# A change to a kernel

A Trainium2 kernel in raw Bass. Each change is traced through the code before it is run; then its result is given, and at the end why.

## The inputs

From the reference program:

~~~python
kernel_name = 'mk_conv_attn_hybrid_d4_conv_nchw128_r2_2c6f0f'
~~~

The reference program's inputs, by name, type and shape:

~~~text
x: float32 [8, 64, 32, 32]
L0_conv_w_theta: float32 [32, 64]
L0_conv_w_phi: float32 [32, 64]
L0_conv_w_g: float32 [32, 64]
L0_conv_w_last: float32 [64, 32]
L1_conv_w_d: float32 [64, 64, 9]
L1_conv_b_d: float32 [64]
L1_conv_w_u: float32 [64, 64, 9]
L1_conv_b_u: float32 [64]
L1_conv_w_r: float32 [64, 64, 9]
L1_conv_b_r: float32 [64]
L1_conv_w_l: float32 [64, 64, 9]
L1_conv_b_l: float32 [64]
L2_attn_Wq: float32 [512, 64]
L2_attn_Wk: float32 [512, 64]
L2_attn_Wv: float32 [512, 64]
L2_attn_Wu: float32 [64, 512]
L2_attn_bu: float32 [64]
L2_ffn_sigma: float32 [16]
L2_ffn_phi: float32 [2048, 16]
L2_ffn_M_u: float32 [4, 3, 64, 64]
L2_ffn_M_phi_plus: float32 [4, 16, 64, 64]
L2_ffn_M_phi_minus: float32 [4, 16, 64, 64]
L2_ffn_log_weights: float32 [4]
L2_ffn_gumbel: float32 [4]
L3_attn_Wq: float32 [64, 64]
L3_attn_bq: float32 [64]
L3_attn_Wk: float32 [64, 64]
L3_attn_bk: float32 [64]
L3_attn_Wv: float32 [64, 64]
L3_attn_bv: float32 [64]
L3_attn_Wo: float32 [64, 64]
L3_attn_bo: float32 [64]
L3_ffn_gate_w: float32 [32, 64]
L3_ffn_gate_b: float32 [32]
L3_ffn_weight1: float32 [32, 65, 256]
L3_ffn_weight2: float32 [32, 257, 64]
~~~

## The kernel

This version passes the check below. Parts that the changes do not touch are left out, as marked.

~~~python
import numpy as np
from contextlib import ExitStack
import concourse.bass as bass
from concourse import mybir
from concourse.alu_op_type import AluOpType as ALU
F32 = mybir.dt.float32
BF16 = mybir.dt.bfloat16
F16 = mybir.dt.float16
ACT = mybir.ActivationFunctionType
AX = mybir.AxisListType
ds = bass.ds
B, C, H, W = 8, 64, 32, 32
T = H * W
P = 2 * C
G = B // 2
HALF = (slice(0, C), slice(C, P))
BANK = 512
# ... lines 18 to 26 left out
    def sb(name, shape, dt=F32):
        return ctx.enter_context(nc.sbuf_tensor(name, shape, dt))
# ... lines 29 to 33 left out
def setup_stage(nc, m, ins):
    WARM = 24
    with ExitStack() as ctx:
        sb, pb, sem = open_pools(nc, ctx)
        w_in, ident_ok, zeroed, const_ok, warm = sem("w_in"), sem("ident_ok"), sem("pads_zeroed"), sem("const_ok"), sem("warmed")
        warm_ps = pb("warm_ps", [P, P])
        with nc.Block() as block:
# ... lines 41 to 55 left out
            def _(pe):
                pe.wait_ge(ident_ok, 1)
                for n in range(WARM):
                    mm = nc.tensor.matmul(warm_ps[:, :], m.ident[:, :], m.ident[:, :], start=True, stop=True)
                mm.then_inc(warm, 1)
            @block.gpsimd
            def _(pool):
                nc.gpsimd.memset(m.ident[:, :], 0.0).then_inc(zeroed, 1)
                nc.gpsimd.memset(m.average[:, :], 0.0).then_inc(zeroed, 1)
                pool.wait_ge(zeroed, 2)
                nc.gpsimd.affine_select(out=m.ident[:, :], in_=m.ident[:, :], compare_op=ALU.not_equal, fill=1.0,
# ... lines 67 to 71 left out
            def _(dve):
# ... lines 73 to 77 left out
                nc.vector.tensor_tensor(m.centre[:, :], m.ident[:, :], m.average[:, :], ALU.subtract)
                nc.vector.tensor_copy(m.ident_bf[:, :], m.ident[:, :])
CB = C // 2
QUAD = 4
NQ = B // QUAD
def nonlocal_stage(nc, m, extra):
# ... lines 84 to 89 left out
    with ExitStack() as ctx:
        sb, pb, sem = open_pools(nc, ctx)
# ... lines 92 to 120 left out
        def rows_of(im):
            return slice(im * CB, (im + 1) * CB)
# ... lines 123 to 127 left out
        with nc.Block() as block:
# ... lines 129 to 152 left out
            def _(pe):
                for p in range(2):
                    mm = nc.tensor.matmul(ps[2][HALF[p], 0:3 * CB], m.w_proj[:, :], m.ident[0:3 * CB, 0:3 * CB], start=True, stop=True)
                mm.then_inc(wt_ok, 1)
                for im in range(QUAD):
                    mm = nc.tensor.matmul(ps[3][rows_of(im), 0:C], m.w_last[:, :], m.ident[0:C, 0:C], start=True, stop=True)
# ... lines 159 to 170 left out
                def values():
                    pe.wait_ge(q_act, 3)
                    pe.wait_ge(q_dve, 5)
                    for half in range(2):
                        for g in (2 * half, 2 * half + 1):
                            for k in range(NB):
                                mm = nc.tensor.matmul(ps[2 + half][:, (g % 2) * BANK + k * C:(g % 2) * BANK + (k + 1) * C], m.x[:, g, k * P:(k + 1) * P],
# ... lines 178 to 201 left out
                def score_t(u):
                    q, c, k = u // (NH * NB), u // NB % NH, u % NB
                    out = [ring[(2 * u + im // 2) % 3][:, (im % 2) * BANK:(im % 2 + 1) * BANK] for im in range(QUAD)]
                    def shifted(pair, start):
                        for im in (2 * pair, 2 * pair + 1):
                            some = slice(im * CB, im * CB + 3)
                            mm = nc.tensor.matmul(out[im], ones[some, :], shift_t[q][some, c * BANK:(c + 1) * BANK], start=start, stop=not start)
# ... lines 209 to 251 left out
                def turn_scale(w):
# ... lines 253 to 255 left out
                    for k in range(NB // NH):
                        mm = nc.tensor.matmul(o_ps[:, k * P:(k + 1) * P], wide[:, q, c * NB // NH + k, :, :].rearrange("p i c -> p (i c)"), m.ident[:, :],
# ... lines 258 to 315 left out
            def _(dve):
# ... lines 317 to 338 left out
                def scale(q):
# ... lines 340 to 342 left out
                    nc.vector.tensor_copy(wide[:, q, :, :, :].rearrange("p k i c -> p (k i) c"),
                                          inv.rearrange("p k i -> p (k i)").to_broadcast([P, NB * QUAD, CB])).then_inc(wide_ok, 1)
# ... lines 345 to 404 left out
def conv_passes(nc, m, lines, first, tag, extra, beside=None):
    LINES = H
    FWD, BWD = LINES - 1, LINES - 2
    with ExitStack() as ctx:
        sb, pb, sem = open_pools(nc, ctx)
# ... lines 410 to 423 left out
        with nc.Block() as block:
            @block.tensor
            def _(pe):
                if beside is not None:
                    beside.tensor_first(pe)
                for n in range(1, FWD + BWD + 1):
# ... lines 430 to 438 left out
                    nc.tensor.matmul(conv[odd], m.ident[:, :], added[n % AHEAD][:, :, :], start=True, stop=False)
# ... lines 440 to 568 left out
def layernorm_stage(nc, m, out_piece, tag, extra=None, by_token=None):
# ... lines 570 to 572 left out
    with ExitStack() as ctx:
        sb, pb, sem = open_pools(nc, ctx)
# ... lines 575 to 583 left out
        with nc.Block() as block:
            @block.tensor
            def _(pe):
# ... lines 587 to 595 left out
                for u in range(N):
# ... lines 597 to 601 left out
                    for j in range(TP):
                        mm = nc.tensor.transpose(back[u % 2][:, j * P:(j + 1) * P], scaled_piece(u)[:, 2 * j:2 * j + 2, :].rearrange("p a c -> p (a c)"), m.ident[:, :])
# ... lines 604 to 619 left out
            def _(dve):
                for u in range(N + 1):
# ... lines 622 to 624 left out
                    if u:
# ... lines 626 to 630 left out
                        nc.vector.tensor_tensor(scaled_piece(u - 1), centred[(u - 1) % (AHEAD + 1)][:, :, :],
                                                inv[:, u - 1, :].to_broadcast([P, 2 * TP, C]), ALU.mult).then_inc(scaled_ok, 1)
# ... lines 633 to 636 left out
WINDOW = 32
CHUNK = 128
SUB = 16
NW = CHUNK // SUB
KEYS = WINDOW + SUB
# ... lines 642 to 645 left out
PER_UNIT = BANK // CHUNK
EARLY = 6
def swap_copies(nc, m, pool, units, done, ready=None):
# ... lines 649 to 656 left out
    for u in units:
        if ready is not None:
            pool.wait_ge(ready, u + 1)
        some = slice(u * PER_UNIT, (u + 1) * PER_UNIT)
        for p in range(2):
            link(nc.gpsimd.tensor_copy(m.swapped[HALF[1 - p], some, WINDOW:PIECE], m.pieces[HALF[p], some, WINDOW:PIECE]))
# ... lines 663 to 681 left out
def window_attention_stage(nc, m, phi_rows):
    NT = 2 * 2 * NW // 2
    LAST = CHUNKS - 1
    SECOND = EARLY * PER_UNIT
    LONG = C + KEYS
    RING = 3
    with ExitStack() as ctx:
        sb, pb, sem = open_pools(nc, ctx)
        queries = sb("queries", [P, 2, NW, HP, SUB])
        xt = [sb(f"win_xt{k}", [P, 4, P]) for k in range(RING)]
        before = sb("win_before", [WINDOW, P])
        shifted = sb("shifted", [P, NT, KEYS])
        probs = sb("win_probs", [P, NT, C])
        probs_t = sb("win_probs_t", [P, 2, 2, 2, P])
        heads_t = sb("win_heads_t", [P, 2, 2, 4, HP, SUB])
        rmax, rsum, rinv = (sb(n, [P, NT]) for n in ("win_max", "win_sum", "win_inv"))
        q_ps = pb("q_ps", [P, 2, HP, CHUNK])
        s_ps = pb("s_ps", [P, 2, BANK])
        t_ps = pb("t_ps", [P, 2, 2, 2, P])
        z_ps = pb("z_ps", [P, 2, 2, 4, HP, SUB])
        o_ps = z_ps[:, 0, 0, 0:2, :, :].rearrange("p j h n -> p (j h n)")
        scored = s_ps[:, :, 0:NW * KEYS].rearrange("p r (v n) -> p r v n", n=KEYS)
        (padded, q_ok, q_act, q_dve, s_ok, cleared, sub_ok, p_ok, pt_ok, pt_act, pt_dve, z_ok, max_ok, sum_ok, inv_ok, n_ok,
         zt_c, o_ok, o_c) = (sem("w_" + n) for n in (
             "padded", "queries", "queries_act", "queries_dve", "scores", "before_cleared", "shifted", "probs", "probs_turned", "pt_act", "pt_dve",
             "heads", "max", "sum", "inv", "normed", "heads_taken", "out", "added"))
        xt_in = [sem(f"w_xt_in{k}") for k in range(RING)]
        MOVES = 6
        def image(p, half):
            return m.pieces if p == half else m.swapped
        def loops(i, d=0):
            return 0 <= i + d <= LAST
        def corners(row):
            return row.rearrange("p (v t k) -> p v t k", t=KEYS // SUB, k=SUB)[:, :, 0::2, :]
        with nc.Block() as block:
            @block.sync
            def _(sp):
                sp.wait_ge(cleared, 1)
                for i in range(CHUNKS):
                    if i in TABLES_AT:
                        hankel_load(m, phi_rows, sp, TABLES_AT.index(i))
                    if i >= RING:
                        sp.wait_ge(z_ok, i - RING + 1)
                    for t in range(4):
                        old = max(WINDOW - t * SUB, 0)
                        if old:
                            src = m.normed[CHUNK - old:CHUNK, i - 1, :] if i % PER_PAIR else before[0:old, :]
                            sp.dma_start(xt[i % RING][0:old, t, :], src).then_inc(xt_in[i % RING], 16)
                        first = t * SUB + old - WINDOW
                        sp.dma_start(xt[i % RING][old:LONG, t, :], m.normed[first:first + LONG - old, i, :]).then_inc(xt_in[i % RING], 16)
            @block.gpsimd
            def _(pool):
                nc.gpsimd.memset(before[:, :], 0.0).then_inc(cleared, 1)
                nc.gpsimd.memset(probs[:, :, KEYS:C], 0.0).then_inc(padded, 1)
                for i in range(CHUNKS):
                    if i == 1:
                        pool.wait_ge(n_ok, 1)
                        swap_copies(nc, m, pool, range(EARLY, 2 * G), m.swapped_early)
                    pool.wait_ge(inv_ok, i + 1)
                    whole = probs[:, :, 0:KEYS]
                    nc.gpsimd.tensor_tensor(whole, whole, rinv[:, :].to_broadcast([P, NT, KEYS]), ALU.mult).then_inc(n_ok, 1)
            @block.tensor
            def _(pe):
                def query(i):
                    if i:
                        pe.wait_ge(q_dve, i)
                        pe.wait_ge(q_act, i)
                    for n in range(HP):
                        for p in range(2):
                            mm = nc.tensor.matmul(q_ps[:, p, n, :], m.win_qk[HALF[p], n, :], m.pieces[HALF[p], i, WINDOW:PIECE], start=True, stop=True)
                    mm.then_inc(q_ok, 1)
                def scores(i):
                    if i == SECOND:
                        pe.wait_ge(m.swap_ok, m.swapped_early + 6)
                    pe.wait_ge(q_act, i + 1)
# ... lines 757 to 764 stand in the diff
                                for c in range(2):
                                    for r in range(2):
                                        j = 4 * high + 2 * jj + c
                                        mm = nc.tensor.matmul(scored[HALF[c], r, 4 * p + 2 * jj + high, :], queries[HALF[r], p, j, :, :].rearrange("p h n -> p (h n)"),
                                                              image(p, r)[HALF[r], i, j * SUB:j * SUB + KEYS], start=False, stop=True, skip_group_check=True)
                    mm.then_inc(s_ok, 1)
                def turn_probs(i):
                    pe.wait_ge(n_ok, i + 1)
                    if i:
                        pe.wait_ge(pt_act, i)
                        pe.wait_ge(pt_dve, i)
                    else:
                        pe.wait_ge(padded, 1)
                    for r in range(2):
                        for p in range(2):
                            for jj in range(2):
                                v = 8 * r + 4 * p + 2 * jj
                                mm = nc.tensor.transpose(t_ps[:, r, p, jj, :], probs[:, v:v + 2, :].rearrange("p a n -> p (a n)"), m.ident[:, :])
                    mm.then_inc(pt_ok, 1)
                def output(i):
                    pe.wait_ge(zt_c, i + 1)
                    for n in range(HP):
                        for p in range(2):
                            mm = nc.tensor.matmul(o_ps[HALF[p], :], m.win_vo[:, n, :], heads_t[:, :, p, :, n, :],
                                                  start=(n == 0), stop=(n == HP - 1), skip_group_check=True)
                    mm.then_inc(o_ok, 1)
                def attend(i):
                    pe.wait_ge(pt_act, i + 1)
                    pe.wait_ge(pt_dve, i + 1)
                    pe.wait_ge(xt_in[i % RING], 16 * MOVES * (i // RING + 1))
                    if i:
                        pe.wait_ge(o_c, i)
                    for p in range(2):
                        for t in range(4):
                            for high in range(2):
                                rows = slice(high * C, high * C + KEYS)
                                for r in range(2):
                                    mm = nc.tensor.matmul(z_ps[HALF[r], high, p, t, :, :].rearrange("p h n -> p (h n)"), xt[i % RING][rows, t, p * C:(p + 1) * C],
                                                          probs_t[rows, r, p, t // 2, (t % 2) * C:(t % 2 + 1) * C], start=True, stop=True)
                    mm.then_inc(z_ok, 1)
                def body(i):
                    if loops(i, 1):
                        scores(i + 1)
                    if loops(i, -1):
                        output(i - 1)
                    turn_probs(i)
                    if loops(i, 2):
                        query(i + 2)
                    attend(i)
                query(0)
                scores(0)
                query(1)
                for i in range(CHUNKS):
                    body(i)
                output(LAST)
            @block.scalar
            def _(act):
                def take_queries(i):
# ... lines 823 to 825 left out
                    nc.scalar.activation(queries[:, 0, :, :, :], q_ps[:, 0, :, :].rearrange("p h (j n) -> p j h n", j=NW), ACT.Copy).then_inc(q_act, 1)
                def exps(i):
# ... lines 828 to 830 left out
                    nc.scalar.activation(probs[:, :, 0:KEYS], shifted[:, :, :], ACT.Exp).then_inc(p_ok, 1)
# ... lines 832 to 853 left out
            def _(dve):
                def take_queries(i):
# ... lines 856 to 858 left out
                    nc.vector.tensor_copy(queries[:, 1, :, :, :], q_ps[:, 1, :, :].rearrange("p h (j n) -> p j h n", j=NW)).then_inc(q_dve, 1)
# ... lines 860 to 862 left out
                def shift(i):
# ... lines 864 to 866 left out
                    for r in range(2):
                        some = slice(r * NT // 2, (r + 1) * NT // 2)
                        nc.vector.tensor_tensor(shifted[:, some, :], scored[:, r, :, :], rmax[:, some].to_broadcast([P, NT // 2, KEYS]), ALU.subtract).then_inc(sub_ok, 1)
                def sums(i):
# ... lines 871 to 873 left out
                    nc.vector.tensor_reduce(rsum[:, :], probs[:, :, 0:KEYS], axis=AX.X, op=ALU.add).then_inc(sum_ok, 1)
# ... lines 875 to 879 left out
                def add(i):
                    dve.wait_ge(o_ok, i + 1)
                    x = m.x_flat[:, i * CHUNK:(i + 1) * CHUNK]
                    nc.vector.scalar_tensor_tensor(out=x, in0=o_ps, scalar=m.win_bias[:, 0:1], in1=x, op0=ALU.add, op1=ALU.add).then_inc(o_c, 1)
# ... lines 884 to 903 left out
FILTERS = 16
SCALES = 4
# ... lines 906 to 925 left out
def spectral_stage(nc, m, phi_rows):
    KP = FILTERS // 2
    SETS = SPANS + 1
    PARTS = ((0, 1), (2, 3), (4,))
    TURN_AT = (2, 4, 6)
    UNITS = G * KP * 2
    with ExitStack() as ctx:
        sb, pb, sem = open_pools(nc, ctx)
# ... lines 934 to 953 left out
        def out_of(lo, cnt, par):
            half, first = lo // (T // 2), lo % (T // 2) // 2
            return o_ps[HALF[par], half, :, first:first + cnt // 2]
# ... lines 957 to 960 left out
        def tokens(g, piece, part):
            some = PARTS[part]
            return ut[g % 2][:, piece, :, some[0]:some[-1] + 1, :, :]
# ... lines 964 to 971 left out
        with nc.Block() as block:
            @block.sync
            def _(sp):
                for g in range(G):
                    for part in range(2):
                        sp.wait_ge(ut_c, len(PARTS) * g + part + 1)
                        some = slice(PARTS[part][0], PARTS[part][-1] + 1)
                        for half in range(2):
                            for piece in range(PIECES16):
                                sp.dma_start(late[g % 2][HALF[half], piece, :, some, :, :], ut[g % 2][HALF[1], piece, :, some, :, :]).then_inc(late_in[g % 2], 16)
# ... lines 982 to 1012 left out
            def _(pe):
                def turn(g, part):
# ... lines 1015 to 1017 left out
                    for n, s in enumerate(PARTS[part]):
                        for par in range(2):
                            src = u if s < SPANS else du
                            first = (SPAN * (SPANS - 1 - s) if s < SPANS else 0) + 1 - par
                            mm = nc.tensor.transpose(turned(g, part)[:, :, n, par, :], src[:, first:first + SPAN - 1:2], m.ident[:, :])
                    mm.then_inc(ut_ok, 1)
                def product(out, g, j, b, s, table, lo, first, last):
                    for n, (hu, hf) in enumerate(PRODUCTS):
                        for a in range(2):
                            mm = nc.tensor.matmul(out[HALF[a], :, :], ut[g % 2][:, hu, b, s, a, :],
                                                  table[:, hf, 2 * j:2 * j + 2, lo + 1 - a:lo + 1 - a + SPAN],
                                                  start=first and n == 0, stop=last and n == len(PRODUCTS) - 1, skip_group_check=True)
                    return mm
                def first_block(out, g, j, b, s, opens):
                    some = slice(2 * j, 2 * j + 2)
                    if b == 0 and j == 0 and s == 0:
                        pe.wait_ge(late_in[g % 2], 128 * (g // 2 + 1))
                    for piece in range(PIECES16):
                        for a in range(2):
                            nc.tensor.matmul(out[HALF[a], :, 0:P + a], late[g % 2][:, piece, b, s, a, :],
                                             m.hankel[:, 0, some, 1 - a:CORNER], start=opens and piece == 0, stop=piece == 1, skip_group_check=True)
                    for n, (hu, hf) in enumerate(PRODUCTS):
                        for a in range(2):
                            mm = nc.tensor.matmul(out[HALF[a], :, P + a:SPAN], ut[g % 2][:, hu, b, s, a, :],
                                                  m.hankel[:, hf, some, CORNER:CORNER + P - a], start=False, stop=n == len(PRODUCTS) - 1, skip_group_check=True)
# ... lines 1043 to 1076 left out
                def autoregressive(g):
# ... lines 1078 to 1083 left out
                    for late in range(2):
                        for seg, (lo, cnt) in enumerate(SEGMENTS):
                            for par in range(2):
                                first = (0 if late else AR - 1) + lo + par
                                bank = (lo // (T // 2), par)
                                mm = nc.tensor.matmul(out_of(lo, cnt, par), ar[:, SCALES - 1 - seg, late, :],
                                                      apart[:, :, first:first + cnt - 1:2], start=bank not in opened, stop=False, skip_group_check=True)
                                opened.add(bank)
                    mm.then_inc(ar_ok, 1)
                def mix(g, j, some):
                    for n in range(2):
                        for seg in some:
                            lo, cnt = SEGMENTS[seg]
                            for table, sums in ((m.mix_hi, sums_hi), (m.mix_lo, sums_hi), (m.mix_hi, sums_lo)):
                                for par in range(2):
                                    mm = nc.tensor.matmul(out_of(lo, cnt, par), table[:, 2 * j + n, SCALES - 1 - seg, par, :],
                                                          sums[:, n, :, par, lo // 2:(lo + cnt) // 2], start=False, stop=False, skip_group_check=True)
# ... lines 1101 to 1191 left out
def linear_attention_stage(nc, m, ins):
# ... lines 1193 to 1196 left out
    with ExitStack() as ctx:
        sb, pb, sem = open_pools(nc, ctx)
# ... lines 1199 to 1207 left out
        s_ps = [pb(f"lin_sps{k}", [P, BANK]) for k in range(2)]
# ... lines 1209 to 1213 left out
        with nc.Block() as block:
# ... lines 1215 to 1218 left out
            def _(pe):
# ... lines 1220 to 1225 left out
                def sum_up(u):
# ... lines 1227 to 1230 left out
                    for t in range(HT4):
                        mm = nc.tensor.matmul(s_ps[g % 2][:, 0:P + 1], kv[u % 2][:, t, 0:P], kv[u % 2][:, t, P:2 * P + 1],
# ... lines 1233 to 1248 left out
                for g in range(G):
                    pe.wait_ge(pq_ok, g + 1)
                    pe.wait_ge(s_c, G)
                    for half in HALVES:
                        if g and half == 0:
                            pe.wait_ge(o_c, 2 * g)
                        for t in range(HT4):
                            tile = half * HT4 + t
                            mm = nc.tensor.matmul(big[half][:, t, 0:P + NH], q_e[g % 2][:, tile * P:(tile + 1) * P], sums[:, g, :], start=True, stop=True)
# ... lines 1258 to 1260 left out
                    for n, half in enumerate(HALVES):
# ... lines 1262 to 1264 left out
                        for t in range(HT4):
                            mm = nc.tensor.transpose(s_ps[half][:, t * P:(t + 1) * P], heads[:, half * HT4 + t, :], m.ident[:, :])
# ... lines 1267 to 1279 left out
            def _(act):
# ... lines 1281 to 1294 left out
                for g in range(G):
                    if g + 1 < G:
                        exp_queries(g + 1)
                    for n, half in enumerate(HALVES):
# ... lines 1299 to 1301 left out
                        nc.scalar.copy(heads_t[:, half * BANK:(half + 1) * BANK], s_ps[half][:, :]).then_inc(t_c, 1)
# ... lines 1303 to 1305 left out
            def _(dve):
                def take_keys(u):
# ... lines 1308 to 1310 left out
                    nc.vector.tensor_tensor(kv[u % 2][:, :, 0:2 * P], big[u % 2][:, :, :],
                                            m.lin_rows[:, :, :].rearrange("p a (b c) -> p b (a c)", b=1).to_broadcast([P, HT4, 2 * P]), ALU.add).then_inc(kv_c, 1)
# ... lines 1313 to 1316 left out
                def mask(g):
                    dve.wait_ge(s_ok, 2 * g + 2)
                    nc.vector.tensor_tensor(sums[:, g, 0:P], s_ps[g % 2][:, 0:P], m.lin_mask[:, :], ALU.mult).then_inc(ksum, 1)
                    nc.vector.tensor_scalar(sums[:, g, P:P + NH], m.lin_mask[:, ::HEAD_DIM], s_ps[g % 2][:, P:P + 1], None, ALU.mult).then_inc(s_c, 1)
# ... lines 1321 to 1325 left out
                for u in range(UNITS):
# ... lines 1327 to 1329 left out
                    if u and u % 2 == 0:
                        mask(u // 2 - 1)
                phi_queries(0)
                mask(G - 1)
                for g in range(G):
                    for n, half in enumerate(HALVES):
                        part = inv[:, half * HT4:(half + 1) * HT4, :]
                        dve.wait_ge(v_ok, 2 * g + n + 1)
                        nc.vector.tensor_scalar(part, big[half][:, :, P:P + NH], m.eps[:, 0:1], None, ALU.add).then_inc(d_ok, 1)
# ... lines 1339 to 1343 left out
                        nc.vector.tensor_tensor(heads[:, half * HT4:(half + 1) * HT4, :].rearrange("p t (h d) -> p t h d", d=HEAD_DIM),
                                                big[half][:, :, 0:P].rearrange("p t (h d) -> p t h d", d=HEAD_DIM),
                                                part.to_broadcast([P, HT4, NH, HEAD_DIM]), ALU.mult).then_inc(h_ok, 1)
# ... lines 1347 to 1361 left out
def expert_stage(nc, m, ins, out):
    with ExitStack() as ctx:
        sb, pb, sem = open_pools(nc, ctx)
# ... lines 1365 to 1392 left out
        with nc.Block() as block:
# ... lines 1394 to 1408 left out
            def _(pe):
                for p in range(2):
                    mm = nc.tensor.transpose(a_ps[0:C, p * EXPERTS:(p + 1) * EXPERTS], (m.gate, m.ex_b2)[p][:, :], m.ident[0:EXPERTS, 0:EXPERTS])
                mm.then_inc(g_t, 1)
                for n in range(G * 2):
                    g, half = n // 2, n % 2
# ... lines 1415 to 1423 left out
                    for t in range(4):
                        mm = nc.tensor.transpose(t_ps[n % 2][:, t * P:(t + 1) * P], m.normed[:, g * 8 + half * 4 + t, :], m.ident[:, :])
                    mm.then_inc(x_t, 1)
                pe.wait_ge(x_c, 2 * G)
                for q in range(QUADS):
                    pe.wait_ge(keep_ok, q + 1)
                    for half in range(2):
                        if q:
                            pe.wait_ge(k_c, half + 1)
                        for t in range(4):
                            tile = half * 4 + t
                            mm = nc.tensor.transpose(t_ps[half][:, t * P:(t + 1) * P], kept[q][:, tile * P:(tile + 1) * P], m.ident[:, :])
# ... lines 1436 to 1443 left out
                for q in range(GROUPS):
                    for e in range(STRIPS):
                        mm = nc.tensor.matmul(h_ps[q // 4][e * STRIP:(e + 1) * STRIP, q % 4, :], pooled[:, q * STRIPS + e, :], m.ex_w1[:, q * STRIPS + e, :],
                                              start=True, stop=True, skip_group_check=True)
                    if q % 4 == 3:
                        mm.then_inc(h_ok, 1)
                for n in range(GROUPS // 2):
# ... lines 1451 to 1453 left out
                    for k in range(4):
                        mm = nc.tensor.transpose(t_ps[n % 2][:, k * P:(k + 1) * P], hidden[:, 2 * n + k // 2, (k % 2) * P:(k % 2 + 1) * P], m.ident[:, :])
                    mm.then_inc(ht_ok, 1)
                pe.wait_ge(ht_c, GROUPS // 2)
                for e in range(0, EXPERTS, 2):
                    for t in range(HT):
                        for p in range(2):
                            mm = nc.tensor.matmul(b_ps[HALF[p], e // 2 * B:(e // 2 + 1) * B], m.ex_w2[:, e + p, t, :],
                                                  hidden_t[:, (e + p) // STRIPS, t, (e + p) % STRIPS, :], start=(t == 0), stop=(t == HT - 1), skip_group_check=True)
                mm.then_inc(m_ok, 1)
                pe.wait_ge(m_c, 2)
                for q in range(QUADS):
                    mm = nc.tensor.transpose(a_ps[:, q * C:(q + 1) * C], made[:, 4 * q:4 * q + 4, :].rearrange("c b e -> c (b e)"), m.ident[0:C, 0:C])
# ... lines 1467 to 1476 left out
            def _(act):
# ... lines 1478 to 1481 left out
                for n in range(2 * G):
                    g, half = n // 2, n % 2
# ... lines 1484 to 1486 left out
                    nc.scalar.copy(xt[:, g, half * 4:half * 4 + 4, :], t_ps[n % 2][:, :].rearrange("p (t c) -> p t c", c=P)).then_inc(x_c, 1)
                for q in range(QUADS):
                    for half in range(2):
                        act.wait_ge(k_t, 2 * q + half + 1)
                        nc.scalar.copy(kept_t[q][:, half * 4:half * 4 + 4, :], t_ps[half][:, :].rearrange("p (t c) -> p t c", c=P)).then_inc(k_c, 1)
# ... lines 1492 to 1497 left out
                for b in range(B):
                    if b % 4 >= 2:
                        rows = slice((b % 4) * EXPERTS, (b % 4 + 1) * EXPERTS)
                        nc.scalar.copy(spread[rows, b // 2, (b % 2) * C:(b % 2 + 1) * C], a_ps[rows, (b // 4) * C:(b // 4 + 1) * C]).then_inc(s_ca, 1)
            @block.vector
            def _(dve):
# ... lines 1504 to 1539 left out
                for p in range(2):
                    nc.vector.tensor_tensor(made[:, :, p::2].rearrange("c b e -> c e b"), b_ps[HALF[p], 0:B * EXPERTS // 2].rearrange("c (e b) -> c e b", b=B),
                                            b2_t[:, p::2].to_broadcast([C, EXPERTS // 2, B]), ALU.add).then_inc(m_c, 1)
                dve.wait_ge(s_t, 1)
                for b in range(B):
                    if b % 4 < 2:
                        rows = slice((b % 4) * EXPERTS, (b % 4 + 1) * EXPERTS)
# ... lines 1547 to 1562 left out
    sb, pb, sem = open_pools(nc, ctx)
# ... lines 1564 to 1571 left out
def weight_loads(m, raw, ins, sp):
# ... lines 1573 to 1576 left out
    def row(name, n):
        return ins[name].rearrange("(a c) -> a c", a=1).to_broadcast([P, n])
# ... lines 1579 to 1589 left out
    for p in range(2):
        cols = slice(p * C, (p + 1) * C)
        load(m.win_bias[HALF[p], 0:1], column("L2_attn_bu"))
# ... lines 1593 to 1608 left out
class LateWeights:
    def __init__(self, nc, m, raw, phi_rows, ctx):
        sb, pb, sem = open_pools(nc, ctx)
# ... lines 1612 to 1614 left out
        self.mask = sb("win_mask", [SUB, KEYS])
# ... lines 1616 to 1625 left out
        (self.edges, self.pad_ok, self.turned_ok, self.taken, self.phi_ok, self.t_ok, self.t_c, self.qk_ok, self.qk_c, self.vo_ok, self.sig_ok,
         self.row_ok, self.exp_ok, self.step, self.pstep, self.diag_ok, self.gain_ok, self.mk, self.rows_out, self.pick_ok) = (sem("ws_" + n) for n in (
# ... lines 1628 to 1639 left out
    def turn_taps(self, n, some):
        for s in some:
            for po in range(2):
                first = 2 * s - po + 1
                mm = self.nc.tensor.transpose(self.turned[:, s, po, :], self.padded[:, n, first:first + 2, :].rearrange("o t i -> o (t i)"), self.m.ident[0:C, 0:C])
# ... lines 1645 to 1655 left out
    def tensor(self, pe, n):
        nc, m, raw = self.nc, self.m, self.raw
        if n in (1, 2):
            for k in range(4 * (n - 1), 4 * n):
                mm = nc.tensor.transpose(self.phi_ps[:, k * P:(k + 1) * P], raw.phi[:, k, :], m.ident[:, :])
            if n == 2:
                mm.then_inc(self.phi_ok, 1)
        if n in (3, 4):
            for h in range(4 * (n - 3), 4 * (n - 2)):
                mm = nc.tensor.transpose(self.wut_ps[0:C, h, :], raw.wu[:, h * C:(h + 1) * C], m.ident[0:C, 0:C])
# ... lines 1666 to 1729 left out
    def vector(self, dve, n):
# ... lines 1731 to 1750 left out
        if n == 6:
            dve.wait_ge(self.pstep, 5)
            nc.vector.tensor_scalar(self.phi_n[:, :], self.phi_ps[:, :], size[:, 2:3], None, ALU.mult).then_inc(self.pstep, 1)
        if n == 7:
            dve.wait_ge(self.pstep, 6)
            nc.vector.tensor_copy(self.phi_t[:, 0, SPAN:SPAN + NEAR], self.phi_n[:, 0:NEAR]).then_inc(self.row_ok, 1)
        if n == 8:
            dve.wait_ge(self.row_ok, 2)
            nc.vector.tensor_tensor(self.phi_t[:, 1, SPAN:SPAN + NEAR], self.phi_n[:, 0:NEAR], self.phi_t[:, 0, SPAN:SPAN + NEAR], ALU.subtract).then_inc(self.row_ok, 1)
        if n == 9:
            dve.wait_ge(self.sig_ok, 2)
            nc.vector.tensor_tensor(size[:, 3:4], size[:, 0:1], raw.sigma[:, 0:1], ALU.mult).then_inc(self.pstep, 1)
            dve.wait_ge(self.pstep, 7)
            nc.vector.tensor_scalar(self.diag[:, :], m.ident[0:FILTERS, 0:FILTERS], size[:, 3:4], None, ALU.mult).then_inc(self.diag_ok, 1)
        if n == 10:
            dve.wait_ge(self.t_ok, 1)
            nc.vector.tensor_copy(self.wut[:, :, :], self.wut_ps[0:C, :, :]).then_inc(self.t_c, 1)
        if n == 11:
            dve.wait_ge(self.qk_ok, 1)
            nc.vector.tensor_scalar(m.win_qk[:, :, :].rearrange("p n c -> p (n c)"), self.qk_ps[:, :, :].rearrange("p h c -> p (h c)"), C ** -0.5, None, ALU.mult).then_inc(self.qk_c, 1)
        if n == 12:
            dve.wait_ge(self.exp_ok, 1)
            nc.vector.reciprocal(col[:, 2:3], col[:, 1:2]).then_inc(self.step, 1)
            dve.wait_ge(self.step, 3)
            nc.vector.tensor_scalar(m.soft[:, :], m.soft[:, :], col[:, 2:3], None, ALU.mult).then_inc(self.step, 1)
            dve.wait_ge(self.step, 4)
            nc.vector.tensor_reduce(m.best[:, :], m.soft[:, :], axis=AX.X, op=ALU.max).then_inc(self.pick_ok, 1)
        if n in (17, 18):
            r = n - 17
            dve.wait_ge(self.vo_ok, 1)
            nc.vector.tensor_copy(m.win_vo[HALF[r], :, :], self.vo_ps[HALF[r], r::2, :])
        if n == 15:
            dve.wait_ge(self.gain_ok, 1)
            nc.vector.tensor_copy(m.gain[:, :], self.gain_ps[:, 0, 0:FILTERS]).then_inc(self.pick_ok, 1)
    def stores(self, block):
        @block.sync
        def _(sp):
            sp.wait_ge(self.row_ok, 3)
            sp.dma_start(self.phi_rows[:, :, 0:SPAN + NEAR], self.phi_t[:, :, 0:SPAN + NEAR]).then_inc(self.rows_out, 16)
            sp.wait_ge(self.both_ok, 3)
            sp.dma_start(self.phi_rows[:, :, SPAN + NEAR:PHI_ROW], self.phi_t[:, :, SPAN + NEAR:PHI_ROW]).then_inc(self.rows_out, 16)
            sp.wait_ge(self.rows_out, 32)
    def masks(self, pool):
        nc, m, mask, mk = self.nc, self.m, self.mask, self.mk
        blocks = m.lin_mask[:, :].rearrange("p (h d) -> p h d", d=HEAD_DIM)
        nc.gpsimd.memset(m.lin_mask[:, :], 1.0).then_inc(mk, 1)
        nc.gpsimd.memset(mask[:, :], 0.0).then_inc(mk, 1)
        pool.wait_ge(mk, 2)
        nc.gpsimd.affine_select(out=blocks, in_=blocks, compare_op=ALU.is_ge, fill=0.0, base=0,
                                pattern=[[-HEAD_DIM, P // HEAD_DIM], [0, HEAD_DIM]], channel_multiplier=1).then_inc(mk, 1)
        pool.wait_ge(mk, 3)
        nc.gpsimd.affine_select(out=blocks, in_=blocks, compare_op=ALU.is_ge, fill=0.0, base=HEAD_DIM - 1,
                                pattern=[[HEAD_DIM, P // HEAD_DIM], [0, HEAD_DIM]], channel_multiplier=-1).then_inc(mk, 1)
        pool.wait_ge(mk, 4)
        nc.gpsimd.affine_select(out=mask[:, :], in_=mask[:, :], compare_op=ALU.is_ge, fill=MASKED, base=-1,
                                pattern=[[1, KEYS]], channel_multiplier=-1).then_inc(mk, 1)
        pool.wait_ge(mk, 5)
# ... lines 1808 to 1816 stand in the diff
        nc.gpsimd.tensor_tensor(both[:, :], self.phi_n[:, 0:NEAR], self.phi_n[:, SPAN:T], ALU.add).then_inc(self.both_ok, 1)
        pool.wait_ge(self.both_ok, 1)
        nc.gpsimd.tensor_copy(phi_t[:, 0, far], both[:, :]).then_inc(self.both_ok, 1)
        pool.wait_ge(self.both_ok, 2)
        nc.gpsimd.tensor_tensor(phi_t[:, 1, far], both[:, :], phi_t[:, 0, far], ALU.subtract).then_inc(self.both_ok, 1)
def spectral_mixing(nc, m, block, step, weights):
    @block.gpsimd
    def _(pool):
        done = [0]
        def link(ins_):
            done[0] += 1
            ins_.then_inc(step, 1)
            pool.wait_ge(step, done[0])
        weights.masks(pool)
        weights.both_parts(pool)
        pool.wait_ge(weights.pick_ok, 1)
        pick, free, shares, gains = m.pick[:, 0, :], m.pick[:, 1, :], m.pick[:, 2:4, :], m.gains
        link(nc.gpsimd.tensor_scalar(pick, m.soft[:, :], m.best[:, :], None, ALU.is_equal))
        link(nc.gpsimd.tensor_scalar(free, pick, -1.0, 1.0, ALU.mult, ALU.add))
        for i in range(1, SCALES):
            for j in range(i):
                link(nc.gpsimd.tensor_tensor(pick[:, i:i + 1], pick[:, i:i + 1], free[:, j:j + 1], ALU.mult))
        link(nc.gpsimd.tensor_tensor(pick, pick, m.soft[:, :], ALU.subtract))
        link(nc.gpsimd.tensor_tensor(shares[:, 0, :], pick, m.soft[:, :], ALU.add))
        link(nc.gpsimd.tensor_scalar(shares[HALF[0], 1, :], shares[HALF[0], 0, :], 1.0, None, ALU.mult))
        link(nc.gpsimd.tensor_scalar(shares[HALF[1], 1, :], shares[HALF[1], 0, :], -1.0, None, ALU.mult))
        pool.wait_ge(weights.pick_ok, 2)
        for i in range(SCALES):
            for sign in range(2):
                link(nc.gpsimd.tensor_scalar(gains[:, sign, i, :], m.gain[:, :], shares[:, sign, i:i + 1], None, ALU.mult))
            link(nc.gpsimd.tensor_scalar(m.ar[:, i, :], m.ar[:, i, :], shares[:, 0, i:i + 1], None, ALU.mult))
            if i:
                link(nc.gpsimd.tensor_tensor(m.ar[:, i, :], m.ar[:, i, :], m.ar[:, i - 1, :], ALU.add))
        pool.wait_ge(m.mats_in, 64)
        for sign, mats in ((0, m.plus), (1, m.minus)):
            for i in range(SCALES):
                by_filter = mats[:, i, :].rearrange("p (k e) -> p k e", e=C)
                link(nc.gpsimd.tensor_tensor(by_filter, by_filter, gains[:, sign, i, :].to_broadcast([P, FILTERS, C]), ALU.mult))
                if i:
                    link(nc.gpsimd.tensor_tensor(mats[:, i, :], mats[:, i, :], mats[:, i - 1, :], ALU.add))
class MixPieces:
    def __init__(self, nc, m, ctx):
        sb, pb, sem = open_pools(nc, ctx)
        self.nc, self.m = nc, m
        self.sizes = sb("mix_sizes", [P, 2 * SCALES])
        self.col, self.cell, self.ones = sb("mix_col", [P, 1]), sb("mix_cell", [1, 1]), sb("mix_ones", [1, P])
        self.scale = sb("mix_up", [P, 1])
        self.table = [sb(f"mix_table{k}", [P, FILTERS * C]) for k in range(2)]
        self.row_ps, self.bound_ps = pb("mix_row_ps", [1, P]), pb("mix_bound_ps", [P, 1])
        self.edge_ok = sem("mp_edge_tokens")
        (self.ones_ok, self.size_ok, self.col_ok, self.row_ok, self.cell_ok, self.bound_ok, self.down_ok, self.scale_ok, self.made) = (sem("mp_" + n) for n in (
            "ones", "sizes", "column", "row", "cell", "bound", "scale_down", "scale_up", "pool_step"))
    def scalar_first(self, act):
        pass
    def tensor_first(self, pe):
        pass
    def taps_ready(self, pe, n, fwd):
# ... lines 1874 to 1886 left out
            nc.vector.tensor_reduce(self.col[:, :], self.sizes[:, :], axis=AX.X, op=ALU.max).then_inc(self.col_ok, 1)
        if n == 11:
            dve.wait_ge(self.row_ok, 1)
            nc.vector.tensor_reduce(self.cell[:, :], self.row_ps[:, :], axis=AX.X, op=ALU.max).then_inc(self.cell_ok, 1)
        if n == 13:
            dve.wait_ge(self.bound_ok, 1)
            nc.vector.tensor_scalar(m.mix_down[:, :], self.bound_ps[:, :], 1.0 / MIX_SIZE, TINY, ALU.mult, ALU.max).then_inc(self.down_ok, 1)
        if n == 14:
            dve.wait_ge(self.down_ok, 1)
            nc.vector.reciprocal(self.scale[:, :], m.mix_down[:, :]).then_inc(self.scale_ok, 1)
    def tensor(self, pe, n):
        nc, m = self.nc, self.m
        if n == 10:
            pe.wait_ge(self.col_ok, 1)
            nc.tensor.matmul(self.row_ps[:, :], self.col[:, :], m.ident[:, :], start=True, stop=True).then_inc(self.row_ok, 1)
        if n == 12:
            pe.wait_ge(self.cell_ok, 1)
            pe.wait_ge(self.ones_ok, 1)
            nc.tensor.matmul(self.bound_ps[:, :], self.ones[:, :], self.cell[:, :], start=True, stop=True).then_inc(self.bound_ok, 1)
    def pool(self, pool):
        nc, m, done = self.nc, self.m, [0]
        def link(ins_):
            done[0] += 1
            ins_.then_inc(self.made, 1)
            pool.wait_ge(self.made, done[0])
        pool.wait_ge(self.scale_ok, 1)
        ar = m.ar[:, :, :].rearrange("p i k -> p (i k)")
        link(nc.gpsimd.tensor_scalar(ar, ar, self.scale[:, 0:1], None, ALU.mult))
        for i in range(SCALES):
            for mats in (m.plus, m.minus):
                link(nc.gpsimd.tensor_scalar(mats[:, i, :], mats[:, i, :], self.scale[:, 0:1], None, ALU.mult))
            for par, op in ((0, ALU.add), (1, ALU.subtract)):
                whole = self.table[par][:, :].rearrange("p (k e) -> p k e", e=C)
                link(nc.gpsimd.tensor_tensor(self.table[par][:, :], m.plus[:, i, :], m.minus[:, i, :], op))
                link(nc.gpsimd.tensor_copy(m.mix_hi[:, :, i, par, :], whole))
                link(nc.gpsimd.tensor_tensor(m.mix_lo[:, :, i, par, :], whole, m.mix_hi[:, :, i, par, :], ALU.subtract))
def hankel_load(m, phi_rows, sp, k):
    first = k * PIECES16 * PHI_ROW + SPAN - 2 * (P - 1) - 1
    late = first + 2 * C
    for piece in range(PIECES16):
        whole = bass.AP(phi_rows.tensor, first + piece * PHI_ROW + CORNER, [[2, P], [1, NEAR + 1 - CORNER]])
        sp.dma_start(m.hankel[:, piece, k, CORNER:], whole).then_inc(m.table_in[k // 2], 16)
    corner = bass.AP(phi_rows.tensor, late, [[2, C], [1, CORNER]])
    sp.dma_start(m.hankel[HALF[1], 0, k, 0:CORNER], corner).then_inc(m.table_in[k // 2], 16)
    corner_low = bass.AP(phi_rows.tensor, late + PHI_ROW, [[2, C], [1, CORNER]])
    sp.dma_start(m.hankel[HALF[0], 0, k, 0:CORNER], corner_low).then_inc(m.table_in[k // 2], 16)
def hankel_sum_load(m, phi_rows, sp, q):
    for k in range(4 * q, 4 * q + 4):
        for piece in range(PIECES16):
            src = bass.AP(phi_rows.tensor, (k * PIECES16 + piece) * PHI_ROW + SPAN + NEAR + 1, [[2, P], [1, 2 * SPAN + 1]])
            sp.dma_start(m.hankel_sum[:, piece, k, :], src).then_inc(m.sum_in[q], 16)
def hybrid_program(nc, ins, out):
    with ExitStack() as whole:
        sb, pb, sem = open_pools(nc, whole)
        m = Memory()
        m.x = sb("x", [P, G, T])
        m.x_flat = m.x[:, :, :].rearrange("p g t -> p (g t)")
# ... lines 1944 to 1950 stand in the diff
        half = FILTERS * SCALES * C
        m.mix_hi = words[:, 0:half].bitcast(F16).rearrange(pieces, k=FILTERS, s=SCALES, a=2)
        m.mix_lo = words[:, half:2 * half].bitcast(BF16).rearrange(pieces, k=FILTERS, s=SCALES, a=2)
        m.mix_down = sb("mix_down", [P, 1])
        m.lin_q, m.lin_o, m.lin_kv = sb("lin_q", [P, P]), sb("lin_o", [P, P]), sb("lin_kv", [P, 2, P])
        m.lin_bias, m.lin_rows, m.lin_mask = sb("lin_bias", [P, 2]), sb("lin_rows", [P, 2, P]), sb("lin_mask", [P, P])
        m.gate, m.gate_b, m.ex_b2 = sb("gate_w", [EXPERTS, C]), sb("gate_b", [P, 1]), sb("ex_b2", [EXPERTS, C])
        m.w_in, m.mats_in, m.ex_in = sem("weights_in"), sem("mats_in"), sem("ex_in")
        m.table_in = [sem(f"table_in{j}") for j in range(FILTERS // 2)]
        m.x_in = [sem(f"x_in{q}") for q in range(2)]
        m.sum_in = [sem(f"sums_in{q}") for q in range(FILTERS // 4)]
        phi_rows = nc.dram_tensor("phi_rows", (FILTERS, PIECES16, PHI_ROW), F16).ap()
        with nc.cleanup_on_exit(), ExitStack() as ctx:
            sb, pb, sem = open_pools(nc, ctx)
            m.rows, m.cols = sb("rows", [P, H, B, ROWP]), sb("cols", [P, W, B, ROWP])
            m.taps_hi, m.taps_lo = sb("taps_hi", [P, 4, SHIFTS, P], F16), sb("taps_lo", [P, 4, SHIFTS, P], BF16)
            m.conv_bias = sb("conv_bias", [P, 4])
            m.w_proj = sb("w_proj", [3 * CB, C])
            m.w_last = sb("w_last", [C, C // 2])
            m.plus, m.minus = (sb("m_" + n, [P, SCALES, FILTERS * C]) for n in ("plus", "minus"))
            m.soft, m.best, m.pick = sb("pick_soft", [P, SCALES]), sb("pick_best", [P, 1]), sb("pick_weights", [P, 4, SCALES])
            m.gain, m.gains = sb("filter_gain", [P, FILTERS]), sb("filter_gains", [P, 2, SCALES, FILTERS])
            raw = raw_weights(nc, ctx)
            mixing_step = sem("mixing_step")
            def loads(block):
                @block.sync
                def _(sp):
                    weight_loads(m, raw, ins, sp)
            setup_stage(nc, m, ins)
            nonlocal_stage(nc, m, loads)
            vertical_passes(nc, m, raw, phi_rows, mixing_step)
            horizontal_passes(nc, m)
        with ExitStack() as late:
            sb, pb, sem = open_pools(nc, late)
            m.normed = sb("normed", [P, G * T // 128, 128])
            with ExitStack() as filters:
                sb, pb, sem = open_pools(nc, filters)
                m.hankel = sb("hankel", [P, PIECES16, FILTERS, NEAR + 1], F16)
                with ExitStack() as ctx:
                    sb, pb, sem = open_pools(nc, ctx)
                    m.pieces, m.swapped = sb("pieces", [P, CHUNKS, PIECE]), sb("pieces_swapped", [P, CHUNKS, PIECE])
                    window_norm_stage(nc, m)
                    window_attention_stage(nc, m, phi_rows)
                sb, pb, sem = open_pools(nc, filters)
                m.hankel_sum = sb("hankel_sum", [P, PIECES16, FILTERS, 2 * SPAN + 1], F16)
                spectral_norm_stage(nc, m, phi_rows)
                spectral_stage(nc, m, phi_rows)
            with ExitStack() as ctx:
                sb, pb, sem = open_pools(nc, ctx)
                m.ex_w1, m.ex_w2 = sb("ex_w1", [C + 1, EXPERTS, HIDDEN]), sb("ex_w2", [P, EXPERTS, HT, C])
                def first_weights(block, out_ok, n):
                    @block.sync
                    def _(sp):
                        expert_load_first(nc, m, ins, sp)
                norm_stage(nc, m, "l", first_weights)
                linear_attention_stage(nc, m, ins)
                norm_stage(nc, m, "e")
# ... lines 2008 to 2021 left out
~~~

## The check

Each version is built for the chip and then run in the instruction-level simulator with its race detector on. The run must end, and the outputs must be finite and agree with the reference within bounds. A version can fail by a data race, a semaphore race, a deadlock, NaN or inf, wrong values, a read of memory that it has not written, or a refusal by the build. The simulator fills memory that was never written with NaN and refuses most reads of bytes that still belong to an earlier tile. The race detector takes semaphore waits and drains, with what follows from them, as order. Queue order serves between TensorE's matmuls and transposes, except in the row-tile case below; on another engine it does not order a compute instruction's write after an earlier compute instruction's read, whatever the distance. It also counts as data races, when nothing orders them, two engines on one PSUM bank and 32-partition quadrant, reads included; two matmuls from different row tiles of one tiling mode into one bank and quadrant; and two Pool instructions in which different Q7 cores both read or both write the same 16 partitions, the cores being counted from each operand's start partition. A wait on an engine's compute instruction covers its earlier compute instructions. Most reads of SBUF or PSUM bytes last written under another tensor's name are refused, padding included.

## Change 1, to the kernel above

~~~diff
--- before.py
+++ after.py
@@ -757,8 +757,10 @@
                     pe.wait_ge(q_dve, i + 1)
                     if i:
                         pe.wait_ge(sub_ok, i * 2)
-                    for r in range(2):
-                        nc.tensor.matmul(corners(s_ps[:, r, 0:NW * KEYS]), m.win_rows[:, :], corners(m.win_mask[:, :]), start=True, stop=True, skip_group_check=True)
+                    for c in range(2):
+                        for r in range(2):
+                            nc.tensor.matmul(corners(s_ps[HALF[c], r, 0:NW * KEYS]), m.win_rows[HALF[r], :], corners(m.win_mask[HALF[r], :]),
+                                             start=True, stop=True, skip_group_check=True)
                     for p in range(2):
                         for jj in range(2):
                             for high in range(2):
@@ -1808,9 +1810,14 @@
         nc.gpsimd.affine_select(out=mask[:, :], in_=mask[:, :], compare_op=ALU.is_ge, fill=MASKED, base=WINDOW,
                                 pattern=[[-1, KEYS]], channel_multiplier=1).then_inc(mk, 1)
         pool.wait_ge(mk, 6)
-        for n in range(NW):
-            nc.gpsimd.tensor_copy(m.win_mask[:, n * KEYS:(n + 1) * KEYS], mask[:, :])
-            nc.gpsimd.tensor_copy(m.win_rows[:, n * SUB:(n + 1) * SUB], m.ident[0:SUB, 0:SUB])
+        nc.gpsimd.memset(m.win_mask[:, :], 0.0).then_inc(mk, 1)
+        nc.gpsimd.memset(m.win_rows[:, :], 0.0).then_inc(mk, 1)
+        pool.wait_ge(mk, 8)
+        for half in range(2):
+            some = slice(half * C, half * C + SUB)
+            nc.gpsimd.tensor_copy(m.win_mask[some, :].rearrange("p (v k) -> p v k", k=KEYS), mask[:, :].rearrange("p (v k) -> p v k", v=1).to_broadcast([SUB, NW, KEYS]))
+            for n in range(C // SUB):
+                nc.gpsimd.tensor_copy(m.win_rows[some, n * SUB:(n + 1) * SUB], m.ident[0:SUB, 0:SUB])
     def both_parts(self, pool):
         nc, both, phi_t, far = self.nc, self.both, self.phi_t, slice(SPAN + NEAR, PHI_ROW)
         pool.wait_ge(self.pstep, 6)
@@ -1944,7 +1951,7 @@
         m.ident, m.ident_bf = sb("ident", [P, P]), sb("ident_bf", [P, P], BF16)
         m.average, m.centre, m.eps = sb("average", [P, P]), sb("centre", [P, P]), sb("eps", [P, 1])
         m.win_qk, m.win_vo = sb("win_qk", [P, HP, P]), sb("win_vo", [P, HP, C])
-        m.win_mask, m.win_rows, m.win_bias = sb("win_maskb", [SUB, NW * KEYS], BF16), sb("win_rows", [SUB, P], BF16), sb("win_bias", [P, 1])
+        m.win_mask, m.win_rows, m.win_bias = sb("win_maskb", [P, NW * KEYS], BF16), sb("win_rows", [P, C], BF16), sb("win_bias", [P, 1])
         m.swap_ok = sem("pieces_swapped_ok")
         m.mix, m.ar = sb("mix", [P, FILTERS, SCALES, 2, C]), sb("ar", [P, SCALES, AR * C])
         words, pieces = m.mix[:, :, :, :, :].rearrange("p k s a e -> p (k s a e)"), "p (k s a e) -> p k s a e"
~~~

### Trace

1. Hunks in order.
   - PE `scores(i)`: one 16-row, 128-column mask matmul per bank `r` becomes four. They run over `c` and `r`, with output `s_ps[HALF[c], r, ...]`, weights `win_rows[HALF[r], :]` and moving operand `win_mask[HALF[r], :]`.
   - `masks(pool)`: two memsets that raise `mk` to 7 and 8, a wait for 8, then copies into rows 0:16 and 64:80.
   - Allocation: `win_maskb` goes from [16, 384] to [128, 384] BF16, and `win_rows` from [16, 128] to [128, 64] BF16.

2. Space. A `[SUB, 384]` tensor already takes 768 bytes on every partition, since fewer partitions do not save space. `win_maskb` stays at 768 bytes and `win_rows` falls from 256 to 128. Nothing grows.

3. Shapes of the new matmuls. `win_rows[HALF[r], :]` is [64, 64], so K = 64 and M = 64. `corners(win_mask[HALF[r], :])` splits 384 as v = 8, t = 3, k = 16 and takes t = 0 and 2, giving [64, 8, 2, 16] with N = 256. The output `corners(s_ps[HALF[c], r, 0:384])` is [64, 8, 2, 16], inside one 2 KiB bank (384 of 512 words). Both operands start at partition 64r and the output at 64c, so the tile position is (64r, 64c), which is legal. Both inputs are BF16 and the output is F32.

4. Does the product give the same mask? Row k of `win_rows` is nonzero only for k in 0..15 of each half, where four identity blocks (`C // SUB` = 4) cover columns 0..63. Output partition 64c + 16h + n receives mask row n. Before, eight blocks over 128 columns gave partition 16q + n the mask row n, which is the same assignment. Rows 16..63 of each half contribute 0 times 0, because both memsets cover all 128 rows. No NaN from unwritten memory can enter the K = 64 sum.

5. Does a later `start=True` destroy an earlier mask? For bank 0 the order is c=0, r=0 (quadrants 0 and 1), then, after a bank 1 matmul, c=1, r=0 (quadrants 2 and 3). The Trainium skill's PSUM page says that a first matmul clears the bits of its bank only in the quadrants it writes. So c=1 leaves the c=0 bits set. The printed `output` has this form too: both `HALF[p]` start in one bank at n = 0 and then accumulate.

6. Score matmuls on top. They use `start=False` at v = 4p + 2jj + high: first p=0, jj=0, high=0 gives v=0; a middle one, p=1, jj=0, high=1, gives 5; the last, p=1, jj=1, high=1, gives 7. All eight windows are written for both c and both r. Corner columns have their bit set and add. The 16 middle columns of each window have it clear and overwrite. The clearing now happens in four pieces, (bank 0 or 1) by (half 0 or 1), which together cover everything that the two full matmuls cleared.

7. Can row tiles collide? Mask matmuls for r=0 are on row tile 0 and write bank 0; those for r=1 are on row tile 64 and write bank 1. The scores take `queries[HALF[r], ...]` and `image(p, r)[HALF[r], ...]` and write `scored[HALF[c], r, ...]`, so row tile r again goes to bank r. No bank and quadrant receives two row tiles. Within one row tile, queue order puts the mask first and the scores after it, so the accumulation is ordered.

8. Other engines on `s_ps`. For i = 0 there is no wait, and no reader of this stage has run yet. For i = 1 the wait is `sub_ok` ≥ 2, for i = 2 it is 4, and for the last i it is 2·LAST. `shift` raises `sub_ok` twice per chunk, once for each r, so the wait covers both banks of chunk i−1. It also covers DVE's earlier work. The new matmuls stand behind the same wait. `mm.then_inc(s_ok, 1)` still hangs on the last score matmul, which covers the earlier matmuls.

9. The Pool sequence. Up to `wait_ge(mk, 6)`: two memsets make 2, and four affine selects make 6. The two new memsets make 8, and `pool.wait_ge(mk, 8)` can be met only when both have landed. Could another engine wait on `mk`? None of the printed lines does; the omitted parts of `LateWeights` are not shown. The printed waits are all `≥` in Pool's own order, so two increments more disturb none of them.

10. Q7 cores. The memset starts at partition 0, so core 4 writes partitions 64..79. The half=1 copies start their output at 64, so core 0 writes those partitions. This is a write by different cores on the same bytes, and the question is whether anything orders it. `pool.wait_ge(mk, 8)` stands between them; the Trainium skill's GPSIMD page asks for such a completion wait before a read of partitions that a different core wrote. The half=0 copies are core 0 on 0..15, as in the memset.

11. Between the copies themselves: all sources, `mask[:, :]` and `m.ident[0:SUB, 0:SUB]`, start at partition 0 and are read by core 0. The outputs are disjoint, namely two halves of `win_mask` and 2·4 blocks of `win_rows`. No pair overlaps. `mask` is last written by the sixth `mk` step, which is waited for.

12. What follows on Pool? `both_parts` works on `phi_n`, `both` and `phi_t`. Then `pool.wait_ge(self.both_ok, 1)` waits on a later Pool instruction and so covers the copies, before `spectral_mixing` touches 128-partition tensors such as `m.soft`, where core 4 would use rows 64..79. That closes the remaining core mixing.

13. Copy operands. `mask` viewed as [16, 1, 48] and broadcast to [16, 8, 48] has a step of zero in the middle dim; the destination is [16, 8, 48] with row step 48. The form matches `m.lin_rows...rearrange(..., b=1).to_broadcast([P, HT4, 2 * P])`. The partitions come from dim 0 alone on both sides. All of it is SBUF, so Pool may touch it. F32 to BF16 conversion happened before as well, so the mask values are unchanged.

14. Readers of the finished tables. PE reads them only in `window_attention_stage`, in a later block. The copies carry no increment of their own, but `both_ok` is raised by Pool after them. The store queue waits for `both_ok` ≥ 3 and then for `rows_out` ≥ 32, before the late stages. How a block ends is not printed; the wait on 3 covers the copies on the store queue, and that PE in a later block comes after them rests on that end. The names `win_maskb` and `win_rows` are the ones last written.

15. Weighing. No fault was met. The riskiest access is the half=1 copy, where core 0 rewrites what core 4 had just zeroed; `pool.wait_ge(mk, 8)` closes it. Next is the split clearing in one bank, which the quadrant rule and disjoint `HALF[c]` close. The forecast is that the version passes, with a small remainder for the omitted lines.

Verdict before the run: it passes the check (chance of passing: 88 in 100).

### Result

The version passed the check. It also gave the right result on a Trainium2 chip.

## Why change 1 passed

A near version deadlocked:

~~~text
DeadlockException: Deadlock detected!
simulate(): machine quiescent with 17 timeline(s) still parked — deadlock:
  Core 0: PL is stuck at I-3865 (TensorCo
~~~

From that version to this one:

~~~diff
--- before.py
+++ after.py
@@ -1813,5 +1813,5 @@
         nc.gpsimd.memset(m.win_mask[:, :], 0.0).then_inc(mk, 1)
         nc.gpsimd.memset(m.win_rows[:, :], 0.0).then_inc(mk, 1)
-        pool.wait_ge(mk, 9)
+        pool.wait_ge(mk, 8)
         for half in range(2):
             some = slice(half * C, half * C + SUB)
~~~

The new code zeroes all 128 rows of `m.win_mask` and `m.win_rows`, then rewrites rows 0:16 and 64:80. The half=1 copies start at partition 64, so core 0 writes partitions that core 4 wrote in the memsets, which start at 0. The Trainium skill's GPSIMD page says consecutive Pool instructions are no barrier between cores and asks for a wait on the producer's semaphore before a read of partitions that a different core wrote. `pool.wait_ge(mk, 8)` is such a wait.

Its number must be both reachable and complete. The first two memsets give 2, the four `affine_select` calls give 6, and the two new memsets give 8. A target of 8 therefore covers both memsets and can be met.

The near version differs only in `pool.wait_ge(mk, 9)`. No ninth increment stands in the printed code, and the later Pool instructions come behind the wait. The message fits: `PL is stuck at I-3865 (TensorCo`, likely the first `tensor_copy` after it; the cut-off text does not name the semaphore. With Pool stopped, `both_ok` is never raised, so `sp.wait_ge(self.both_ok, 3)` would wait too, a likely part of the 17 parked timelines.

A version with a lower target was not run. By the check's rule and the GPSIMD page it would leave at least one memset unordered with the half=1 copies.

The trace in hindsight. Steps 9 and 10 decided it: the count of `mk` to 8, and the wait that stands between core 4's zeroing and core 0's rewriting. The near version's deadlock agrees with step 9's count, since 9 could not be met. Step 9 left open whether omitted lines use `mk`; the pass shows no fault from them. Step 14 rested on the unprinted end of a block and on where `stores` is called; the pass settles in the simulator that PE reads finished tables, and the correct chip run agrees.

To carry over. When a change adds semaphore increments and a new wait on Pool, count every increment up to that wait: the target must include each producer whose bytes are rewritten behind it, unless another wait or a drain orders the two, and must not exceed the total.
